# A change to a kernel

A Trainium2 kernel in raw Bass. Each change is traced through the code before it is run; then its result is given, and at the end why.

## The inputs

The reference program's inputs, by name, type and shape:

~~~text
x: float32 [8, 256, 256]
condB_t: float32 [8]
itok_B_34_63: int32 [8]
fside_Bx16xSxS_0: float32 [8, 16, 256, 256]
mask_Bx1xSxS_bk0: bool [8, 1, 256, 256]
L0_cond_W1: float32 [128, 512]
L0_cond_b1: float32 [512]
L0_cond_W2: float32 [512, 512]
L0_cond_b2: float32 [512]
L0_cond_Wsc: float32 [512, 256]
L0_cond_bsc: float32 [256]
L0_cond_Wsh: float32 [512, 256]
L0_cond_bsh: float32 [256]
L0_cond_gamma: float32 [256, 256]
L0_cond_beta: float32 [256, 256]
L0_cond_W_in: float32 [256, 256]
L0_cond_b_in: float32 [256]
L0_cond_W_out: float32 [256, 256]
L0_cond_b_out: float32 [256]
L1_cond_W_ada: float32 [256, 512]
L1_cond_b_ada: float32 [512]
L1_cond_Wq: float32 [256, 256]
L1_cond_bq: float32 [256]
L1_cond_Wk: float32 [256, 256]
L1_cond_bk: float32 [256]
L1_cond_Wv: float32 [256, 256]
L1_cond_bv: float32 [256]
L1_cond_Wo: float32 [256, 256]
L1_cond_bo: float32 [256]
L1_cond_W1: float32 [256, 1024]
L1_cond_b1: float32 [1024]
L1_cond_W2: float32 [1024, 256]
L1_cond_b2: float32 [256]
L1_cond_g2: float32 [256]
L1_cond_beta2: float32 [256]
~~~

## The kernel

This version passes the check below. Parts that the changes do not touch are left out, as marked.

~~~python
from contextlib import ExitStack
import concourse.bass as bass
from concourse import mybir
F32 = mybir.dt.float32
F32R = mybir.dt.float32r
I32 = mybir.dt.int32
U8 = mybir.dt.uint8
ALU = mybir.AluOpType
ACT = mybir.ActivationFunctionType
P = 128
B, S, D = 8, 256, 256
H, DH = 16, 16
# ... lines 13 to 15 left out
NC = D // P
NF = FF // P
NH = HID // P
GROUPS, GH = 4, 4
# ... lines 20 to 30 left out
for _name, _n in (("b1", NH), ("b2", NH), ("bsc", NC), ("bsh", NC), ("b_in", NC), ("ada", 2 * NC),
                  ("bq", NC), ("bk", NC), ("bv", NC), ("bo", NC), ("ff1", NF), ("g2", NC), ("beta2", NC)):
# ... lines 33 to 35 left out
WAT = {}
# ... lines 37 to 40 left out
CAT = {}
# ... lines 42 to 45 left out
HI, LO = range(2)
STACK = ((HI, LO, HI), (HI, HI, LO))
KROWS = 3 * DH
# ... lines 49 to 55 left out
def head_at(n):
    g, band = divmod(n, GH)
    chunk, odd = divmod(g, 2)
# ... lines 59 to 61 left out
class Chain:
    def __init__(self, sem, per, held=False):
        self.sem, self.per, self.held = sem, per, held
    def start(self, b, at=0):
        self.b, self.at = b, at
        return self
    def link(self, engine, instruction):
        self.at += 1
        assert self.at <= self.per
        instruction.then_inc(self.sem, 1)
        engine.wait_ge(self.sem, self.b * self.per + self.at)
        if self.held:
            hold(engine)
def need(engine, sem, value):
    if not isinstance(value, int) or value > 0:
        engine.wait_ge(sem, value)
def build(nc, x_tok, x_feat, cond_t, step_t, fside, mask, gbT, wmain, wcond, vecs, consts, rows, out):
    with ExitStack() as ctx:
        def sb(name, shape, dt=F32):
            return ctx.enter_context(nc.sbuf_tensor(name, shape, dt))
        def psum(name):
            return ctx.enter_context(nc.psum_tensor(name, [P, 512], F32))
        def sem(name):
            return ctx.enter_context(nc.semaphore(name))
        w = sb("w", [P, NW])
        gb = sb("gb", [P, 2, NC * S])
# ... lines 88 to 105 left out
        h1t = sb("h1t", [P, NH, B])
        h2 = sb("h2", [P, NH, B])
        half_sc = sb("half_sc", [P, NC, B])
        half_sh = sb("half_sh", [P, NC, B])
        ada = sb("ada", [P, 2 * NC, B])
        bq4 = sb("bq4", [P, NC])
        bov = sb("bov", [P, NC])
# ... lines 113 to 121 stand in the diff
        mid = sb("mid", [P, NC * S])
        mst = sb("mst", [P, 6])
        mag = sb("mag", [P, 2])
        mst2 = sb("mst2", [P, 2])
        x1 = sb("x1", [P, NC, D])
        xn = sb("xn", [P, NC * D])
        xaT = sb("xaT", [P, NC, S])
# ... lines 129 to 131 left out
        vpad = sb("vpad", [P, NC, H, 2 * DH])
        m8 = sb("m8", [P, NC * S], U8)
        maskneg = sb("maskneg", [P, NC * S])
        bias = sb("bias", [P, GROUPS, GH, NC * S])
# ... lines 136 to 140 left out
        rinvx = sb("rinvx", [P, NC, H, DH])
        room2 = sb("room2", [P, 2 * GH * NC * S + NF * S])
        probT = room2[:, 0:2 * GH * NC * S].rearrange("p (n s) -> p n s", n=2 * GH)
        fT = room2[:, 2 * GH * NC * S:].rearrange("p (m s) -> p m s", m=NF)
# ... lines 145 to 159 left out
        ln2, ln3, ln4 = (newton_buffers(f"ln{i}", n) for i, n in ((2, 1), (3, NC), (4, NC)))
# ... lines 161 to 163 left out
        M0, M1, M2 = psum("M0"), psum("M1"), psum("M2")
        def W(name):
            at, k, n = WAT[name]
            return w[:, at:at + k * n].rearrange("p (k n) -> p k n", k=k)
        def CW(name):
            at, k, n = CAT[name]
            return cw[:, at:at + k * n].rearrange("p (k n) -> p k n", k=k)
        def col(name, i=0, n=1):
            return vec[:, COLS[name][0] + i:COLS[name][0] + i + n]
        def halves(t):
            return t[:, :].rearrange("p (c n) -> p c n", c=2)
        small_loaded, weights_loaded, cond_loaded, xall_loaded = map(
            sem, ("small_loaded", "weights_loaded", "cond_loaded", "xall_loaded"))
        x_loaded, mask_loaded = sem("x_loaded"), sem("mask_loaded")
        bias_loaded = [sem(f"bias_loaded{g}") for g in range(GROUPS)]
        out_stored = sem("out_stored")
        ident_ready, zeros_ready = sem("ident_ready"), sem("zeros_ready")
        st1_ready, st1_done, var1_ready, std1_ready, angle_ready, emb_ready, embt_ready, embs_ready = map(
            sem, ("st1_ready", "st1_done", "var1_ready", "std1_ready", "angle_ready", "emb_ready",
                  "embt_ready", "embs_ready"))
        w1_done, h1_ready, h1t_ready, h1s_ready, w2_done, h2_ready, wsc_done, wada_done, bov_done, setup_ready = map(
            sem, ("w1_done", "h1_ready", "h1t_ready", "h1s_ready", "w2_done", "h2_ready", "wsc_done",
                  "wada_done", "bov_done", "setup_ready"))
        v_setup = Chain(sem("v_setup"), 64)
        bias_ready, qk_done, smax_done, exp_done, tr_done, pt_dve, pt_act = map(
            sem, ("bias_ready", "qk_done", "smax_done", "exp_done", "tr_done", "pt_dve", "pt_act"))
        pv_done = sem("pv_done")
        xb_ready, y_ready, tanh_ready, hin_ready, win_done, mid_ready = map(
            sem, ("xb_ready", "y_ready", "tanh_ready", "hin_ready", "win_done", "mid_ready"))
        mst_ready, mst_done, seed2, rs2, wout_done, x1_ready = map(
# ... lines 194 to 201 stand in the diff
        rinv_ready, rinvx_ready, r_done, r_ready, ctx_ready, wo_done, x2_ready = map(
            sem, ("rinv_ready", "rinvx_ready", "r_done", "r_ready", "ctx_ready", "wo_done", "x2_ready"))
        seed4, rs4, x2b_ready, x2n_ready, n2t_done, hT_ready = map(
            sem, ("seed4", "rs4", "x2b_ready", "x2n_ready", "n2t_done", "hT_ready"))
        ff1_done, u_ready, uth_ready, f_ready, ff2_done, out_ready = map(
            sem, ("ff1_done", "u_ready", "uth_ready", "f_ready", "ff2_done", "out_ready"))
        v_apply, v_ln2a, v_ln2b, v_ln3, v_ln4 = (
            Chain(sem(n), k) for n, k in (("v_apply", 4), ("v_ln2a", 2), ("v_ln2b", 4), ("v_ln3", 4), ("v_ln4", 4)))
        p_rs2, p_rs3, p_rs4 = (Chain(sem(n), 6, True) for n in ("p_rs2", "p_rs3", "p_rs4"))
# ... lines 211 to 223 left out
        def _(sp):
# ... lines 225 to 230 left out
            sp.dma_start(gb[:, :, :], gbT).then_inc(weights_loaded, 16)
            sp.dma_start(brow[:, :, :], rows.partition_broadcast(P)).then_inc(weights_loaded, 16)
            sp.dma_start(w[:, :], wmain).then_inc(weights_loaded, 16)
            def load_x(b):
                need(sp, xb_ready, b)
                need(sp, v_apply.sem, 4 * b - 3)
# ... lines 237 to 239 left out
            def load_bias(b, g):
                need(sp, smax_done, 16 * (b - 1) + GH * (g + 1))
                hold(sp)
                sp.dma_start(bias[:, g, :, :], fside[b, g, :, :]).then_inc(bias_loaded[g], 16)
            def restack(b, c):
                need(sp, qk_done, 16 * (b - 1) + 8 * (c + 1))
                hold(sp)
                for i in range(2):
                    for j, part in enumerate(STACK[i]):
                        sp.dma_start(
                            stack[DH * j:DH * (j + 1), i, 8 * c:8 * c + 8, :].bitcast(F32),
                            parts[i, part, :, c * S:(c + 1) * S].rearrange("(h d) s -> d h s", d=DH).bitcast(F32))\
                          .then_inc(stack_loaded[c], 16)
            def turn(b, att, proj, layer0, post):
                if proj:
                    need(sp, mask_ready, b + 1)
# ... lines 256 to 261 stand in the diff
                        sp.wait_ge(hi_ready, 2 * b + 3 + i)
                        sp.wait_ge(lo_ready, 2 * b + 3 + i)
# ... lines 264 to 270 stand in the diff
                if layer0 and not (isinstance(b, int) and b == B - 3):
                    load_x(b + 3)
                if proj:
                    load_bias(b + 1, 3)
                    restack(b + 1, 1)
                if post:
                    sp.wait_ge(out_ready, b)
# ... lines 278 to 291 left out
        def _(pool):
# ... lines 293 to 298 left out
            def rsqrt(b, chain, t, n, seeded, done):
                c = chain.start(b)
                pool.wait_ge(seeded, b + 1)
                hold(pool)
                c.link(pool, nc.gpsimd.tensor_scalar(t["n"][:, :], t["v"][:, :], -0.5, None, ALU.mult))
                r = t["s"][:, :].bitcast(F32)
                for i in range(3):
                    for j in range(n):
                        a = nc.gpsimd.tensor_scalar(t["a"][:, j:j + 1], r[:, j:j + 1], r[:, j:j + 1],
                                                    t["n"][:, j:j + 1], ALU.mult, ALU.mult)
                    c.link(pool, a)
                    for j in range(n):
                        a = nc.gpsimd.tensor_scalar(t["r"][:, j:j + 1], t["a"][:, j:j + 1], 1.5,
                                                    r[:, j:j + 1], ALU.add, ALU.mult)
                    if i < 2:
                        c.link(pool, a)
                    r = t["r"][:, :]
                a.then_inc(done, 1)
            def mask_heads(b, g, heads):
                if 0 in heads:
                    pool.wait_ge(bias_loaded[g], 16 * b + 16)
                for i in heads:
                    nc.gpsimd.tensor_tensor(bias[:, g, i, :], bias[:, g, i, :], maskneg[:, :],
                                            ALU.add).then_inc(bias_ready, 1)
            pool.wait_ge(weights_loaded, 48)
# ... lines 324 to 356 stand in the diff
            pe.wait_ge(ident_ready, 3)
            pe.wait_ge(st1_ready, 1)
            mm(pe, M1[:, 0:2 * B], mean_of[:, :], st1[:, :, :]).then_inc(st1_done, 1)
            pe.wait_ge(cond_loaded, 16)
            pe.wait_ge(emb_ready, 1)
            for m in range(NH):
                last = mm(pe, M0[:, m * B:(m + 1) * B], CW("w1")[:, 0, m * P:(m + 1) * P], emb[:, 0, :])
            last.then_inc(w1_done, 1)
            pe.wait_ge(embs_ready, 1)
            for m in range(2 * NC):
                for k in range(NC):
                    last = mm(pe, M2[:, m * B:(m + 1) * B], CW("wada")[:, k, m * P:(m + 1) * P],
# ... lines 369 to 378 left out
            for j, name in enumerate(("wsc", "wsh")):
                for m in range(NC):
                    for k in range(NH):
                        at = (j * NC + m) * B
                        last = mm(pe, M0[:, at:at + B], CW(name)[:, k, m * P:(m + 1) * P], h2[:, k, :],
# ... lines 384 to 387 left out
            for m in range(NC):
                for k in range(NC):
                    last = mm(pe, M1[:, m:m + 1], W("o")[:, k, m * P:(m + 1) * P],
                              col("bv", k), k == 0, k == NC - 1)
            last.then_inc(bov_done, 1)
            pe.wait_ge(setup_ready, 1)
            def scores(b, n):
# ... lines 395 to 397 left out
                need(pe, smax_done, 16 * b + n - 1)
# ... lines 399 to 402 left out
            def turned_out(b, n):
                by_act, count = moved(b, n)
                need(pe, pt_act if by_act else pt_dve, count)
# ... lines 406 to 413 left out
            def values(b, g):
                for n in range(GH * g, GH * (g + 1)):
                    if n + 1 == GH * (g + 1) or moved(0, n)[0] != moved(0, GH * g + GH - 1)[0]:
                        turned_out(b, n)
                pe.wait_ge(v_ready, b + 1)
                if g == 0:
                    need(pe, ctx_ready, b)
                for k in range(NC):
                    for i in range(GH):
                        h, band, c, odd = head_at(GH * g + i)
                        last = mm(pe, context[32 * band:32 * band + 32, c * S:(c + 1) * S], vpad[:, k, h, :],
                                  probT[:, (g % 2) * GH + i, k * S:(k + 1) * S],
                                  k == 0 and odd == 0, k == NC - 1 and odd == 1)
                last.then_inc(pv_done, 1)
            def features_out(bank, name, src):
                for m in range(NC):
                    for k in range(NC):
                        last = mm(pe, bank[:, m * S:(m + 1) * S], W(name)[:, k, m * P:(m + 1) * P], src[:, k, :],
                                  k == 0, k == NC - 1)
                return last
            def tokens_out(bank, name, src, add=None):
                for t in range(NC):
                    for k in range(NC):
                        last = mm(pe, bank[:, t * D:(t + 1) * D], src[:, k, t * P:(t + 1) * P], W(name)[:, k, :],
                                  k == 0, k == NC - 1)
                    if add is not None:
                        for c in range(NC):
                            last = nc.tensor.matmul(bank[:, t * D + c * P:t * D + (c + 1) * P],
                                                    add[:, c, t * P:(t + 1) * P], ident[:, :],
# ... lines 443 to 445 left out
            def turned(bank, src):
                for c in range(NC):
                    for t in range(NC):
                        last = nc.tensor.transpose(bank[:, c * S + t * P:c * S + (t + 1) * P],
                                                   src[:, t * D + c * P:t * D + (c + 1) * P], ident[:, :])
                return last
            def ff1(b, j, bank):
                pe.wait_ge(hT_ready, 2 * b)
                for i in range(2):
                    m = 2 * j + i
                    for k in range(NC):
                        last = mm(pe, bank[:, i * S:(i + 1) * S], W("ff1")[:, k, m * P:(m + 1) * P], hT[:, k, :],
                                  k == 0, k == NC - 1)
                last.then_inc(ff1_done, 1)
            def ff2(b, t, ks):
                for k in ks:
                    last = mm(pe, M1[:, t * D:(t + 1) * D], fT[:, k, t * P:(t + 1) * P], W("ff2")[:, k, :],
                              k == 0, k == NF - 1)
                return last
# ... lines 465 to 471 stand in the diff
                        for t in range(NC):
                            last = nc.tensor.transpose(
                                M2[:, c * S + t * P:c * S + (t + 1) * P],
                                rinvx[:, t, 8 * c:8 * c + 8, :].rearrange("p h d -> p (h d)"), ident[:, :])
                    last.then_inc(r_done, 1)
                if s == 2 and att:
# ... lines 478 to 487 stand in the diff
                    else:
# ... lines 489 to 528 stand in the diff
                    last = ff2(b, t, range(part * NF // 2, (part + 1) * NF // 2))
                    if s == 15:
                        last.then_inc(ff2_done, 1)
            def turn(b, att, proj, layer0, post):
                for s in range(16):
                    if att:
                        scores(b, s)
                    if s == 1 and post:
                        values(b - 1, GROUPS - 1)
                    if att and s % 4 == 1 and s > 1:
                        values(b, s // 4 - 1)
                    filler(b, s, att, proj, layer0, post)
                    if s == 0:
                        if post:
                            turn_probs(b - 1, 15)
                    elif att:
# ... lines 545 to 547 left out
        def _(act):
# ... lines 549 to 551 left out
            nc.scalar.activation(embh[:, :, :], emb[:, :, :], ACT.Tanh, scale=0.5).then_inc(embt_ready, 1)
            act.wait_ge(h1_ready, 1)
            nc.scalar.activation(h1t[:, :, :], h1[:, :, :], ACT.Tanh, scale=0.5).then_inc(h1t_ready, 1)
            act.wait_ge(var1_ready, 1)
            nc.scalar.activation(rstd1[:, :], var1[:, :], ACT.Sqrt).then_inc(std1_ready, 1)
            def exps(b, n):
                h = head_at(n)[0]
                act.wait_ge(smax_done, 16 * b + n + 1)
                need(act, tr_done, 16 * b + n - 1)
                if n == 0:
                    need(act, rinv_ready, b)
                for t in range(NC):
                    last = nc.scalar.activation(prob[:, n % 2, t, :], sneg[:, n % 2, t, :], ACT.Exp,
                                                bias=negmax[:, t, h:h + 1], scale=-1.0,
                                                accum_out=rsum[:, t, h:h + 1])
                last.then_inc(exp_done, 1)
# ... lines 568 to 574 stand in the diff
                    act.wait_ge(r_done, b)
                    need(act, ctx_ready, b - 1)
                    nc.scalar.activation(rbc[:, :], M2[:, :], ACT.Copy).then_inc(r_ready, 1)
                if s == 2 and att:
                    act.wait_ge(v_done, b + 1)
                    need(act, pv_done, 4 * b)
                    for odd in range(2):
                        src = M1[:, :].rearrange("p (t h o d) -> p t h o d", t=NC, o=2, d=DH)
# ... lines 583 to 601 stand in the diff
                        act.wait_ge(xres_ready, 2 * b + 2)
                    for c in range(NC):
# ... lines 604 to 634 stand in the diff
                    for i in range(2):
                        m = 2 * j + i
                        nc.scalar.activation(uT[:, m, :], bank[:, i * S:(i + 1) * S], ACT.Identity,
                                             bias=col("ff1", m)).then_inc(u_ready, 1)
                    act.wait_ge(u_ready, 8 * b - 8 + 2 * (j + 1))
                    nc.scalar.activation(uth[:, 2 * j:2 * j + 2, :], uT[:, 2 * j:2 * j + 2, :], ACT.Tanh,
                                         scale=0.5 * 1.702).then_inc(uth_ready, 1)
            def move(b, n):
                act.wait_ge(tr_done, 16 * b + n + 1)
                need(act, pv_done, 4 * b + n // GH - 1)
                nc.scalar.activation(probT[:, n % 8, :], trans[n % 2][:, :], ACT.Copy).then_inc(pt_act, 1)
            def turn(b, att, proj, layer0, post):
                for s in range(16):
                    if att:
                        exps(b, s)
                    if att and s - 1 in ACT_MOVES:
                        move(b, s - 1)
                    filler(b, s, att, proj, layer0, post)
# ... lines 653 to 655 left out
        def _(dve):
# ... lines 657 to 661 left out
            c.link(dve, last)
            for i in range(B):
                last = v.bn_aggr(bna[:, i, :], bns[:, i, :])
            c.link(dve, last)
            v.tensor_copy(st1[:, 0, :], bna[:, :, 0])
            c.link(dve, v.tensor_tensor(st1[:, 1, :], bna[:, :, 0], bna[:, :, 0], ALU.mult))
            v.tensor_tensor(st1[:, 1, :], st1[:, 1, :], bna[:, :, 1], ALU.add).then_inc(st1_ready, 1)
            dve.wait_ge(small_loaded, 64)
            v.tensor_scalar(tb[:, :], tb[:, :], 5000.0, None, ALU.mult)
            c.link(dve, v.tensor_copy(angle[:, 2, :], tsi[:, :]))
            c.link(dve, v.tensor_scalar(angle[:, 2, :], angle[:, 2, :], 0.01, 4000.0, ALU.mult, ALU.mult))
            v.tensor_scalar(angle[:, 0, :], tb[:, :], cst[:, C_F0:C_F0 + 1], None, ALU.mult)
            v.tensor_scalar(angle[:, 1, :], angle[:, 2, :], cst[:, C_F1:C_F1 + 1], None, ALU.mult)
            c.link(dve, v.tensor_scalar(angle[:, 2, :], angle[:, 2, :], cst[:, C_F1:C_F1 + 1], None, ALU.mult))
            v.tensor_scalar(turns[:, 0, :], angle[:, 0, :], 1 / TURN, cst[:, C_T0:C_T0 + 1], ALU.mult, ALU.add)
            v.tensor_scalar(turns[:, 1, :], angle[:, 1, :], 1 / TURN, None, ALU.mult)
            c.link(dve, v.tensor_scalar(turns[:, 2, :], angle[:, 2, :], 1 / TURN, 0.25, ALU.mult, ALU.add))
            c.link(dve, v.tensor_scalar(turns[:, :, :], turns[:, :, :], MAGIC, None, ALU.add))
            c.link(dve, v.tensor_scalar(turns[:, :, :], turns[:, :, :], MAGIC, None, ALU.subtract))
            for part in (TURN1, TURN2, TURN3):
                c.link(dve, v.scalar_tensor_tensor(out=angle[:, :, :], in0=turns[:, :, :], scalar=-part,
                                                   in1=angle[:, :, :], op0=ALU.mult, op1=ALU.add))
            v.tensor_scalar(angle[:, 0, :], angle[:, 0, :], cst[:, C_O0:C_O0 + 1], None, ALU.add)
            c.link(dve, v.tensor_scalar(angle[:, 2, :], angle[:, 2, :], TURN / 4, None, ALU.add))
            v.tensor_scalar(angle[:, :, :], angle[:, :, :], ARC, -ARC, ALU.min, ALU.max).then_inc(angle_ready, 1)
            def silu(t, x):
                c.link(dve, v.scalar_tensor_tensor(out=x, in0=t, scalar=1.0, in1=x, op0=ALU.add, op1=ALU.mult))
                return v.tensor_scalar(x, x, 0.5, None, ALU.mult)
            def plus_col(o, x, name, n):
                return v.tensor_tensor(o, x, col(name, 0, n).unsqueeze(2).to_broadcast([P, n, B]), ALU.add)
            def small(bank, at, n):
                return bank[:, at * B:(at + n) * B].rearrange("p (m b) -> p m b", b=B)
            dve.wait_ge(w1_done, 1)
            plus_col(h1[:, :, :], small(M0, 0, NH), "b1", NH).then_inc(h1_ready, 1)
            dve.wait_ge(embt_ready, 1)
            c.link(dve, v.scalar_tensor_tensor(out=embh[:, :, :], in0=embh[:, :, :], scalar=1.0,
                                               in1=emb[:, :, :], op0=ALU.add, op1=ALU.mult))
            v.tensor_scalar(embh[:, :, :], embh[:, :, :], 0.5, None, ALU.mult).then_inc(embs_ready, 1)
            dve.wait_ge(st1_done, 1)
            c.link(dve, v.tensor_copy(mean1[:, :], M1[:, 0:B]))
            c.link(dve, v.tensor_tensor(var1[:, :], mean1[:, :], mean1[:, :], ALU.mult))
            c.link(dve, v.scalar_tensor_tensor(out=var1[:, :], in0=var1[:, :], scalar=-1.0, in1=M1[:, B:2 * B],
                                               op0=ALU.mult, op1=ALU.add))
            v.tensor_scalar(var1[:, :], var1[:, :], EPS, None, ALU.add).then_inc(var1_ready, 1)
            dve.wait_ge(h1t_ready, 1)
            silu(h1t[:, :, :], h1[:, :, :]).then_inc(h1s_ready, 1)
            dve.wait_ge(wada_done, 1)
            c.link(dve, plus_col(ada[:, :, :], small(M2, 0, 2 * NC), "ada", 2 * NC))
            v.tensor_scalar(ada[:, 0:NC, :], ada[:, 0:NC, :], 1.0, None, ALU.add)
            v.tensor_scalar(bq4[:, :], col("bq", 0, NC), DH ** -0.5, None, ALU.mult)
            dve.wait_ge(w2_done, 1)
            plus_col(h2[:, :, :], small(M1, 0, NH), "b2", NH).then_inc(h2_ready, 1)
            dve.wait_ge(std1_ready, 1)
# ... lines 715 to 720 stand in the diff
            v.tensor_scalar(half_sc[:, :, :], half_sc[:, :, :], 0.5, None, ALU.mult)
            c.link(dve, v.tensor_scalar(half_sh[:, :, :], half_sh[:, :, :], 0.5, None, ALU.mult))
            dve.wait_ge(bov_done, 1)
            v.tensor_tensor(bov[:, :], M1[:, 0:NC], col("bo", 0, NC), ALU.add)\
             .then_inc(setup_ready, 1)
            def softmax_max(b, n):
                h = head_at(n)[0]
                dve.wait_ge(qk_done, 16 * b + n + 1)
                dve.wait_ge(bias_ready, 16 * b + n + 1)
                need(dve, exp_done, 16 * b + n - 1)
                for t in range(NC):
                    if t == 0:
                        hold(dve)
                    last = v.tensor_tensor_reduce(
                        out=sneg[:, n % 2, t, :], in0=score[n % 2][:, t * S:(t + 1) * S],
                        in1=bias[:, n // GH, n % GH, t * S:(t + 1) * S], scale=-1.0, scalar=HUGE,
                        op0=ALU.add, op1=ALU.min, accum_out=negmax[:, t, h:h + 1])
                last.then_inc(smax_done, 1)
            def probs_out(b, n):
                dve.wait_ge(tr_done, 16 * b + n + 1)
                need(dve, pv_done, 4 * b + n // GH - 1)
# ... lines 742 to 751 stand in the diff
                                           half_sc[:, m, bass.ds(b, 1)], half_sh[:, m, bass.ds(b, 1)],
                                           ALU.mult, ALU.add)
                last.then_inc(y_ready, 1)
            def silu_out(b, k):
                dve.wait_ge(tanh_ready, 2 * b + 1 + k)
                if k == 0:
# ... lines 758 to 764 stand in the diff
                                            ALU.arith_shift_right))
                v.tensor_scalar(t["s"][:, :], t["h"][:, :], -1.0, SEED, ALU.mult, ALU.add).then_inc(seeded, 1)
            def token_stats(b, chain, t, x, seeded):
                c = chain.start(b)
                for i in range(NC):
                    last = v.bn_stats(t["bs"][:, i, :], x[:, i, :])
                c.link(dve, last)
# ... lines 772 to 774 left out
                c.link(dve, last)
                c.link(dve, v.tensor_scalar(t["v"][:, :], t["ba"][:, :, 1], EPS, None, ALU.add))
                seed(b, c, t, seeded)
            def token_norm(o, x, t):
                for i in range(NC):
                    last = v.tensor_scalar(o[:, i * D:(i + 1) * D], x[:, i, :], t["ba"][:, i, 0:1],
                                           t["r"][:, i:i + 1], ALU.subtract, ALU.mult)
                return last
            def before(b, s, att, proj, layer0, post):
                n2 = b + 2
                if s == 0 and post:
                    dve.wait_ge(exp_done, 16 * b)
                    v.reciprocal(rinv[:, :, :], rsum[:, :, :]).then_inc(rinv_ready, 1)
                    dve.wait_ge(rinv_ready, b)
                    need(dve, r_done, b - 1)
                    v.tensor_copy(rinvx[:, :, :, :], rinv[:, :, :].unsqueeze(3).to_broadcast([P, NC, H, DH]))\
                     .then_inc(rinvx_ready, 1)
                if s == 2 and post:
# ... lines 793 to 812 stand in the diff
                    dve.wait_ge(x1_ready, n2 + 1)
# ... lines 814 to 823 stand in the diff
                    hold(dve)
                    c.link(dve, v.bn_aggr(ln2["ba"][:, 0, :], mst[:, :]))
                    v.tensor_copy(mag[:, 0:1], ln2["ba"][:, 0, 0:1])
# ... lines 827 to 833 stand in the diff
                    c.link(dve, v.scalar_tensor_tensor(out=ln2["a"][:, :], in0=mst2[:, 0:1], scalar=mst2[:, 0:1],
# ... lines 835 to 855 stand in the diff
                if s == 15 and post:
                    dve.wait_ge(ff2_done, b)
                    dve.wait_ge(x2b_ready, b)
                    need(dve, out_stored, 16 * (b - 1))
                    v.tensor_tensor(outt[:, :], M1[:, :], x2b[:, :], ALU.add).then_inc(out_ready, 1)
            def turn(b, att, proj, layer0, post):
                for s in range(16):
                    if att:
                        softmax_max(b, s)
                    before(b, s, att, proj, layer0, post)
                    if s == 0:
                        if post:
                            probs_out(b - 1, 15)
                    elif att and s - 1 not in ACT_MOVES:
                        probs_out(b, s - 1)
                    after(b, s, att, proj, layer0, post)
            turns_of_the_loop(dve, turn)
def kernel(**inputs):
# ... lines 874 to 891 left out
    fside = a["fside_Bx16xSxS_0"][:, order].reshape(B, GROUPS, GH, NC, P, S).transpose(0, 1, 4, 2, 3, 5)
    l0, l1 = "L0_cond_", "L1_cond_"
    arrays = {
# ... lines 895 to 898 left out
        "fside": fside.reshape(B, GROUPS, P, GH, NC * S),
# ... lines 900 to 905 left out
        "vecs": np.concatenate([columns(a[n]) for n in (
            l0 + "b1", l0 + "b2", l0 + "bsc", l0 + "bsh", l0 + "b_in", l1 + "b_ada", l1 + "bq", l1 + "bk",
# ... lines 908 to 922 left out
~~~

## The check

Each version is built for the chip and then run in the instruction-level simulator with its race detector on. The run must end, and the outputs must be finite and agree with the reference within bounds. A version can fail by a data race, a semaphore race, a deadlock, NaN or inf, wrong values, a read of memory that it has not written, or a refusal by the build. The simulator fills memory that was never written with NaN and refuses most reads of bytes that still belong to an earlier tile. The race detector takes semaphore waits and drains, with what follows from them, as order. Queue order serves between TensorE's matmuls and transposes, except in the row-tile case below; on another engine it does not order a compute instruction's write after an earlier compute instruction's read, whatever the distance. It also counts as data races, when nothing orders them, two engines on one PSUM bank and 32-partition quadrant, reads included; two matmuls from different row tiles of one tiling mode into one bank and quadrant; and two Pool instructions in which different Q7 cores both read or both write the same 16 partitions, the cores being counted from each operand's start partition. A wait on an engine's compute instruction covers its earlier compute instructions. Most reads of SBUF or PSUM bytes last written under another tensor's name are refused, padding included.

## Change 1, to the kernel above

~~~diff
--- before.py
+++ after.py
@@ -113,9 +113,8 @@
         xt = sb("xt", [P, NC * D])
         xf = sb("xf", [P, NC * S])
         xb = sb("xb", [P, NC * D])
-        lnw = sb("lnw", [P, 2, NC * S])
-        lna, lny = lnw[:, 0, :], lnw[:, 1, :]
-        qk_full = lnw
+        lna = sb("lna", [P, NC * S])
+        lny = sb("lny", [P, NC * S])
         qk_part = sb("qk_part", [P, 2, 2, NC * S], F32R)
         lnt = sb("lnt", [P, NC * S])
         hin = sb("hin", [P, NC * S])
@@ -194,8 +193,8 @@
             sem, ("mst_ready", "mst_done", "seed2", "rs2", "wout_done", "x1_ready"))
         seed3, rs3, xn_ready, nt_done, xaT_ready, xres_ready = map(
             sem, ("seed3", "rs3", "xn_ready", "nt_done", "xaT_ready", "xres_ready"))
-        q_done, k_done, v_done, full_ready, hi_ready, lo_ready, parts_stored, stack_loaded0, stack_loaded1, v_ready = map(
-            sem, ("q_done", "k_done", "v_done", "full_ready", "hi_ready", "lo_ready", "parts_stored",
+        q_done, k_done, v_done, hi_ready, lo_ready, parts_stored, stack_loaded0, stack_loaded1, v_ready = map(
+            sem, ("q_done", "k_done", "v_done", "hi_ready", "lo_ready", "parts_stored",
                   "stack_loaded0", "stack_loaded1", "v_ready"))
         stack_loaded = (stack_loaded0, stack_loaded1)
         mask_ready, mask_read = sem("mask_ready"), sem("mask_read")
@@ -256,6 +255,7 @@
                     hold(sp)
                     sp.dma_start(m8[:, :], mask[b + 1, :, :]).then_inc(mask_loaded, 16)
                     load_bias(b + 1, 0)
+                    load_bias(b + 1, 1)
                     for c in range(2):
                         need(sp, stack_loaded[c], 96 * b + 96)
                     for i in range(2):
@@ -264,7 +264,6 @@
                         hold(sp)
                         sp.dma_start(parts[i, :, :, :].rearrange("a p n -> p a n").bitcast(F32),
                                      qk_part[:, i, :, :].bitcast(F32)).then_inc(parts_stored, 16)
-                    load_bias(b + 1, 1)
                     sp.wait_ge(parts_stored, 32 * b + 64)
                     restack(b + 1, 0)
                     load_bias(b + 1, 2)
@@ -324,33 +323,34 @@
             def turn(b, att, proj, layer0, post):
                 n1, n2 = b + 1, b + 2
                 if att:
-                    mask_heads(b, 3, (0, 1))
+                    for g in (2, 3):
+                        mask_heads(b, g, range(GH))
                 if post:
                     rsqrt(b - 1, p_rs4, ln4, NC, seed4, rs4)
+                if layer0:
+                    rsqrt(n2, p_rs2, ln2, 1, seed2, rs2)
+                if post:
                     need(pool, out_ready, b - 1)
                     nc.gpsimd.tensor_tensor(halves(x2b), x2[:, :, :],
                                             brow[:, R_FF2, :].unsqueeze(1).to_broadcast([P, NC, D]),
                                             ALU.add).then_inc(x2b_ready, 1)
-                if layer0:
-                    rsqrt(n2, p_rs2, ln2, 1, seed2, rs2)
-                if att:
-                    mask_heads(b, 3, (2, 3))
                 if layer0:
                     need(pool, x1_ready, n2)
                     pool.wait_ge(x_loaded, 32 * n2 + 32)
                     nc.gpsimd.tensor_tensor(halves(xb), halves(xt),
                                             brow[:, R_OUT, :].unsqueeze(1).to_broadcast([P, NC, D]),
                                             ALU.add).then_inc(xb_ready, 1)
-                if layer0:
-                    rsqrt(n2, p_rs3, ln3, NC, seed3, rs3)
                 if proj:
                     pool.wait_ge(mask_loaded, 16 * n1 + 16)
                     need(pool, bias_ready, 16 * n1)
                     hold(pool)
                     nc.gpsimd.tensor_scalar(maskneg[:, :], m8[:, :], MASKED, None, ALU.mult).then_inc(mask_ready, 1)
                     pool.wait_ge(mask_ready, n1 + 1)
-                    for g in range(3):
-                        mask_heads(n1, g, range(GH))
+                    mask_heads(n1, 0, range(GH))
+                if layer0:
+                    rsqrt(n2, p_rs3, ln3, NC, seed3, rs3)
+                if proj:
+                    mask_heads(n1, 1, range(GH))
             turns_of_the_loop(pool, turn)
         @block.tensor
         def _(pe):
@@ -465,7 +465,7 @@
             def filler(b, s, att, proj, layer0, post):
                 n1, n2 = b + 1, b + 2
                 if s == 1 and post:
-                    need(pe, full_ready, 4 * b + 4 if att else 0)
+                    need(pe, lo_ready, 2 * b + 2 if att else 0)
                     need(pe, u_ready, 8 * b - 8)
                     pe.wait_ge(rinvx_ready, b)
                     for c in range(NC):
@@ -478,10 +478,11 @@
                     need(pe, out_ready, b - 1)
                     pe.wait_ge(xaT_ready, 2 * b + 2)
                     tokens_out(M1, "v", xaT).then_inc(v_done, 1)
-                if s == 3 and proj:
-                    pe.wait_ge(xn_ready, n1 + 1)
-                    turned(M0, xn).then_inc(nt_done, 1)
-                if s == 3 and post:
+                if s == 3 and layer0:
+                    pe.wait_ge(hin_ready, 2 * n2 + 1)
+                    need(pe, x1_ready, n2)
+                    features_out(M0, "in", halves(hin)).then_inc(win_done, 1)
+                if s == 4 and post:
                     pe.wait_ge(ctx_ready, b)
                     if att:
                         pe.wait_ge(v_ready, b + 1)
@@ -489,40 +490,41 @@
                         pe.wait_ge(out_ready, b - 1)
                     pe.wait_ge(xres_ready, 2 * b)
                     tokens_out(M1, "o", ctxT, xres).then_inc(wo_done, 1)
-                if s == 4 and layer0:
-                    pe.wait_ge(hin_ready, 2 * n2 + 1)
-                    need(pe, xaT_ready, 2 * n1 + 2 if proj else 0)
-                    features_out(M0, "in", halves(hin)).then_inc(win_done, 1)
-                if s == 5 and proj:
-                    pe.wait_ge(xaT_ready, 2 * n1 + 2)
-                    need(pe, full_ready, 4 * n1)
-                    need(pe, r_ready, b)
-                    need(pe, u_ready, 8 * b - 8)
-                    features_out(M2, "q", xaT).then_inc(q_done, 1)
-                if s == 6 and layer0:
+                if s == 5 and layer0:
                     pe.wait_ge(mst_ready, n2 + 1)
                     pe.wait_ge(mid_ready, 2 * n2 + 2)
                     mm(pe, M0[:, 0:2], mean_of[:, :], mag[:, :]).then_inc(mst_done, 1)
                 if s == 6 and proj:
-                    pe.wait_ge(full_ready, 4 * n1 + 2)
+                    pe.wait_ge(xn_ready, n1 + 1)
+                    if layer0:
+                        pe.wait_ge(v_ln2b.sem, 4 * n2 + 1)
+                    turned(M0, xn).then_inc(nt_done, 1)
+                if s == 7 and proj:
+                    pe.wait_ge(xaT_ready, 2 * n1 + 2)
+                    need(pe, lo_ready, 2 * n1)
+                    need(pe, r_ready, b)
+                    need(pe, u_ready, 8 * b - 8)
+                    features_out(M2, "q", xaT).then_inc(q_done, 1)
+                if s == 8 and proj:
+                    pe.wait_ge(lo_ready, 2 * n1 + 1)
                     features_out(M2, "k", xaT).then_inc(k_done, 1)
-                if s == 7 and post:
+                if s == 8 and post:
                     pe.wait_ge(x2n_ready, b)
                     turned(M1, x2n).then_inc(n2t_done, 1)
-                if s == 10 and layer0:
+                if s == 11 and layer0:
                     pe.wait_ge(hin_ready, 2 * n2 + 2)
                     pe.wait_ge(v_ln2b.sem, 4 * n2 + 1)
+                    need(pe, xaT_ready, 2 * n1 + 2 if proj else 0)
                     tokens_out(M0, "out", halves(hin)).then_inc(wout_done, 1)
-                if s in (8, 9, 10, 11) and post:
-                    j = s - 8
+                if s in (9, 10, 11, 12) and post:
+                    j = s - 9
                     if j == 1:
-                        need(pe, full_ready, 4 * n1 + 4 if proj else 0)
+                        need(pe, lo_ready, 2 * n1 + 2 if proj else 0)
                         pe.wait_ge(r_ready, b)
                     if j >= 2:
                         pe.wait_ge(u_ready, 8 * b - 8 + 2 * (j - 1))
                     ff1(b, j, (M1, M2)[j % 2])
-                if s in (12, 13, 14, 15) and post:
-                    t, part = divmod(s - 12, 2)
+                for t, part in {13: ((0, 0),), 14: ((0, 1), (1, 0)), 15: ((1, 1),)}.get(s, ()) if post else ():
                     if t == 0:
                         pe.wait_ge(f_ready, 4 * b - 2 + 2 * part)
                     pe.wait_ge(u_ready, 8 * b - 2)
@@ -568,7 +570,7 @@
             def tanh_of(b, k):
                 act.wait_ge(y_ready, 2 * b + 1 + k)
                 need(act, hin_ready, 2 * b + k)
-                nc.scalar.activation(lnt[:, :], lny, ACT.Tanh).then_inc(tanh_ready, 1)
+                nc.scalar.activation(lnt[:, :], lny[:, :], ACT.Tanh).then_inc(tanh_ready, 1)
             def filler(b, s, att, proj, layer0, post):
                 n1, n2 = b + 1, b + 2
                 if s == 1 and post:
@@ -583,19 +585,19 @@
                         dst = vpad[:, :, :, odd * DH:(odd + 1) * DH].rearrange("p t (h o) d -> p t h o d", o=2)
                         last = nc.scalar.activation(dst[:, :, :, odd, :], src[:, :, :, odd, :], ACT.Copy)
                     last.then_inc(v_ready, 1)
-                if s == 3 and layer0:
+                if s == 1 and layer0:
                     tanh_of(n2, 0)
-                if s == 3 and post:
+                if s == 4 and post:
                     act.wait_ge(wo_done, b)
                     need(act, x2b_ready, b - 1)
                     nc.scalar.activation(x2[:, :, :], halves(M1), ACT.Copy).then_inc(x2_ready, 1)
-                if s == 3 and att:
+                if s == 4 and att:
                     act.wait_ge(xaT_ready, 2 * b + 2)
                     need(act, wo_done, b)
                     for c in range(NC):
                         nc.scalar.activation(xres[:, c, :], xaT[:, c, :], ACT.Identity,
                                              bias=bov[:, c:c + 1]).then_inc(xres_ready, 1)
-                if s == 3 and proj:
+                if s == 6 and proj:
                     act.wait_ge(nt_done, n1 + 1)
                     if att:
                         act.wait_ge(v_done, b + 1)
@@ -604,31 +606,29 @@
                         at = ada[:, NC + c, bass.ds(n1, 1)]
                         nc.scalar.activation(xaT[:, c, :], M0[:, c * S:(c + 1) * S], ACT.Identity,
                                              bias=at, scale=ada[:, c, bass.ds(n1, 1)]).then_inc(xaT_ready, 1)
-                if s == 4 and layer0:
+                if s == 3 and layer0:
                     act.wait_ge(win_done, n2 + 1)
                     for m in range(NC):
                         nc.scalar.activation(mid[:, m * S:(m + 1) * S], M0[:, m * S:(m + 1) * S], ACT.Identity,
                                              bias=col("b_in", m)).then_inc(mid_ready, 1)
-                if s in (5, 6) and proj:
-                    i = s - 5
+                if s in (7, 8) and proj:
+                    i = s - 7
                     act.wait_ge((q_done, k_done)[i], n1 + 1)
-                    act.wait_ge(hin_ready, 2 * n2 + 1 if layer0 else 2 * n1 + 2)
+                    need(act, parts_stored, 32 * n1)
+                    need(act, lo_ready, 2 * n1)
                     for c in range(NC):
-                        nc.scalar.activation(qk_full[:, i, c * S:(c + 1) * S], M2[:, c * S:(c + 1) * S],
-                                             ACT.Identity, bias=bq4[:, c:c + 1] if i == 0 else col("bk", c),
-                                             scale=DH ** -0.5 if i == 0 else 1.0).then_inc(full_ready, 1)
-                    act.wait_ge(full_ready, 4 * n1 + 2 + 2 * i)
-                    need(act, parts_stored, 32 * n1)
-                    nc.scalar.activation(qk_part[:, i, HI, :], qk_full[:, i, :], ACT.Copy).then_inc(hi_ready, 1)
-                if s == 8 and layer0:
+                        last = nc.scalar.activation(qk_part[:, i, HI, c * S:(c + 1) * S], M2[:, c * S:(c + 1) * S],
+                                                    ACT.Identity, bias=bq4[:, c:c + 1] if i == 0 else col("bk", c))
+                    last.then_inc(hi_ready, 1)
+                if s == 9 and layer0:
                     tanh_of(n2, 1)
-                if s == 7 and post:
+                if s == 8 and post:
                     act.wait_ge(n2t_done, b)
                     for c in range(NC):
                         nc.scalar.activation(hT[:, c, :], M1[:, c * S:(c + 1) * S], ACT.Identity,
                                              bias=col("beta2", c), scale=col("g2", c)).then_inc(hT_ready, 1)
-                if s in (8, 9, 10, 11) and post:
-                    j = s - 8
+                if s in (9, 10, 11, 12) and post:
+                    j = s - 9
                     act.wait_ge(ff1_done, 4 * b - 4 + j + 1)
                     bank = (M1, M2)[j % 2]
                     need(act, f_ready, 4 * (b - 1))
@@ -715,6 +715,7 @@
             v.reciprocal(rstd1[:, :], rstd1[:, :])
             dve.wait_ge(weights_loaded, 48)
             v.tensor_scalar(W("ff2"), W("ff2"), 0.5, None, ALU.mult)
+            v.tensor_scalar(W("q"), W("q"), DH ** -0.5, None, ALU.mult)
             dve.wait_ge(wsc_done, 1)
             plus_col(half_sc[:, :, :], small(M0, 0, NC), "bsc", NC)
             c.link(dve, plus_col(half_sh[:, :, :], small(M0, NC, NC), "bsh", NC))
@@ -742,10 +743,10 @@
                 v.tensor_copy(probT[:, n % 8, :], trans[n % 2][:, :]).then_inc(pt_dve, 1)
             def apply(b, k, src, mean, rstd):
                 c = v_apply.start(b, 2 * k)
-                need(dve, lo_ready, 2 * b - 2 * (k == 0))
-                c.link(dve, v.scalar_tensor_tensor(out=lna, in0=src, scalar=mean, in1=gb[:, 0, :],
+                need(dve, hin_ready, 2 * b + k)
+                c.link(dve, v.scalar_tensor_tensor(out=lna[:, :], in0=src, scalar=mean, in1=gb[:, 0, :],
                                                    op0=ALU.subtract, op1=ALU.mult))
-                c.link(dve, v.scalar_tensor_tensor(out=lna, in0=lna, scalar=rstd, in1=gb[:, 1, :],
+                c.link(dve, v.scalar_tensor_tensor(out=lna[:, :], in0=lna[:, :], scalar=rstd, in1=gb[:, 1, :],
                                                    op0=ALU.mult, op1=ALU.add))
                 for m in range(NC):
                     last = v.tensor_scalar(lny[:, m * S:(m + 1) * S], lna[:, m * S:(m + 1) * S],
@@ -758,7 +759,7 @@
                     need(dve, wout_done, b)
                 else:
                     dve.wait_ge(win_done, b + 1)
-                v.scalar_tensor_tensor(out=hin[:, :], in0=lnt[:, :], scalar=1.0, in1=lny,
+                v.scalar_tensor_tensor(out=hin[:, :], in0=lnt[:, :], scalar=1.0, in1=lny[:, :],
                                        op0=ALU.add, op1=ALU.mult).then_inc(hin_ready, 1)
             def seed(b, c, t, seeded):
                 c.link(dve, v.tensor_scalar(t["h"][:, :], t["v"][:, :].bitcast(I32), 1, None,
@@ -793,20 +794,20 @@
                     dve.wait_ge(pv_done, 4 * b)
                     dve.wait_ge(r_ready, b)
                     v.tensor_tensor(ctxT[:, :, :], halves(context), halves(rbc), ALU.mult).then_inc(ctx_ready, 1)
-                if s == 4 and layer0:
+                if s == 2 and layer0:
                     silu_out(n2, 0)
-                if s == 4 and post:
+                if s == 5 and post:
                     dve.wait_ge(x2_ready, b)
                     token_stats(b - 1, v_ln4, ln4, x2, seed4)
-                if s == 6 and post:
+                if s == 8 and post:
                     dve.wait_ge(rs4, b)
                     token_norm(x2n, x2, ln4).then_inc(x2n_ready, 1)
                 if s == 8 and layer0:
                     dve.wait_ge(rs2, n2 + 1)
                     apply(n2, 1, mid[:, :], mst2[:, 0:1], ln2["r"][:, 0:1])
-                if s == 9 and layer0:
+                if s == 10 and layer0:
                     silu_out(n2, 1)
-                if s == 11 and layer0:
+                if s == 12 and layer0:
                     dve.wait_ge(wout_done, n2 + 1)
                     dve.wait_ge(xb_ready, n2 + 1)
                     v.tensor_tensor(x1[:, :, :], halves(M0), halves(xb), ALU.add).then_inc(x1_ready, 1)
@@ -814,10 +815,10 @@
                     token_stats(n2, v_ln3, ln3, x1, seed3)
             def after(b, s, att, proj, layer0, post):
                 n1, n2 = b + 1, b + 2
-                if s == 2 and layer0:
+                if s == 0 and layer0:
                     dve.wait_ge(x_loaded, 32 * n2 + 32)
                     apply(n2, 0, xf[:, :], mean1[:, bass.ds(n2, 1)], rstd1[:, bass.ds(n2, 1)])
-                if s == 5 and layer0:
+                if s == 4 and layer0:
                     c = v_ln2a.start(n2)
                     dve.wait_ge(mid_ready, 2 * n2 + 2)
                     c.link(dve, v.bn_stats(mst[:, :], mid[:, :]))
@@ -827,7 +828,7 @@
                     v.scalar_tensor_tensor(out=mag[:, 1:2], in0=ln2["ba"][:, 0, 0:1], scalar=ln2["ba"][:, 0, 0:1],
                                            in1=ln2["ba"][:, 0, 1:2], op0=ALU.mult, op1=ALU.add)\
                      .then_inc(mst_ready, 1)
-                if s == 6 and layer0:
+                if s == 5 and layer0:
                     c = v_ln2b.start(n2)
                     dve.wait_ge(mst_done, n2 + 1)
                     c.link(dve, v.tensor_copy(mst2[:, :], M0[:, 0:2]))
@@ -835,21 +836,26 @@
                                                        in1=mst2[:, 1:2], op0=ALU.mult, op1=ALU.subtract))
                     c.link(dve, v.tensor_scalar(ln2["v"][:, :], ln2["a"][:, :], -1.0, EPS, ALU.mult, ALU.add))
                     seed(n2, c, ln2, seed2)
-                if s in (6, 7) and proj:
-                    i = s - 6
+                if s in (8, 9) and proj:
+                    i = s - 8
                     dve.wait_ge(hi_ready, 2 * n1 + 1 + i)
                     need(dve, parts_stored, 32 * n1)
-                    v.tensor_tensor(qk_part[:, i, LO, :], qk_full[:, i, :], qk_part[:, i, HI, :].bitcast(F32),
-                                    ALU.subtract).then_inc(lo_ready, 1)
-                if s in (9, 10, 11, 12) and post:
-                    j = s - 9
+                    for c in range(NC):
+                        at = slice(c * S, (c + 1) * S)
+                        last = v.scalar_tensor_tensor(out=qk_part[:, i, LO, at], in0=M2[:, at],
+                                                      scalar=bq4[:, c:c + 1] if i == 0 else col("bk", c),
+                                                      in1=qk_part[:, i, HI, at].bitcast(F32),
+                                                      op0=ALU.add, op1=ALU.subtract)
+                    last.then_inc(lo_ready, 1)
+                if s in (10, 11, 12, 13) and post:
+                    j = s - 10
                     dve.wait_ge(uth_ready, 4 * b - 4 + j + 1)
                     if j == 0:
                         need(dve, ff2_done, b - 1)
                     v.scalar_tensor_tensor(out=fT[:, 2 * j:2 * j + 2, :], in0=uth[:, 2 * j:2 * j + 2, :],
                                            scalar=1.0, in1=uT[:, 2 * j:2 * j + 2, :], op0=ALU.add,
                                            op1=ALU.mult).then_inc(f_ready, 1)
-                if s == 13 and layer0:
+                if s == 15 and layer0:
                     dve.wait_ge(rs3, n2 + 1)
                     need(dve, nt_done, n2)
                     token_norm(xn, x1, ln3).then_inc(xn_ready, 1)
~~~

### Trace

1. Hunks in order.
   - `lnw` is split into `lna` and `lny`; `qk_full` goes.
   - `full_ready` is removed.
   - SP: `load_bias(b+1,1)` moves ahead of the parts stores.
   - Pool: masking is regrouped and the `rsqrt` calls reordered.
   - PE: "in" goes to s=3, `wo` to 4, the mean matmul to 5, `nt` to 6, q to 7, k to 8, "out" to 11, ff1 to 9–12, ff2 to 13–15. Banks M0, M1 and M2 are involved.
   - ACT: the same fillers move; HI comes straight from M2.
   - DVE setup: `W("q")` is scaled. `apply` waits on `hin_ready`. LO reads M2. Slots move.

2. Scaling of q. `v.tensor_scalar(W("q"), W("q"), DH ** -0.5, ...)` follows `dve.wait_ge(weights_loaded, 48)`. It precedes the DVE instruction that increments `setup_ready`, and PE waits on that before its turns. `bq4` carries the same 0.25, and ACT drops its `scale`. The value is unchanged.

3. Is LO legal, and is HI complete? `in0=M2[:, at]` is the only PSUM tensor input; the scalar is a `[P,1]` column and `in1` is SBUF. The Trainium skill's PSUM page allows VectorE one PSUM tensor input. `hi_ready` is on the second ACT instruction, which covers the first. DVE waits `2*n1+1+i`: for n1=0, 1 then 2. HI rewrites wait `parts_stored` 32*n1 and `lo_ready` 2*n1, so both readers of the old HI are closed.

4. M2 order. q waits `lo_ready` 2*n1, `r_ready` b and `u_ready` 8b-8. k waits `lo_ready` 2*n1+1, so ACT and DVE have finished with q. ff1 j=1 waits 2*n1+2. The reciprocal transposes at s=1 wait 2*b+2. No two engines meet in that bank.

5. M0 order. "in" waits `x1_ready` n2, which covers the last M0 read of the previous turn. The mean matmul waits `mid_ready` 2*n2+2. `nt` waits `v_ln2b.sem` 4*n2+1, the increment on `tensor_copy(mst2, M0[:, 0:2])`. "out" waits `xaT_ready` 2*n1+2, so ACT has read the turned tile. Closed.

6. M1 order. v is read before `wo` by `v_ready`. The x2n transpose waits `x2n_ready`, which follows ACT's x2 read. ff1 j=0 waits `hT_ready` 2b. ff2 waits `u_ready` 8b-2, which covers j=2. The map runs (0,0), (0,1), (1,0), (1,1): column half 0 finishes before half 1 starts, so clearing bits breaks no open sum. Part 1 at s=14 waits `f_ready` 4b, produced by DVE at s=13.

7. `lny` and `lnt`. `apply(b,k)` waits `hin_ready` 2b+k, the count of earlier silu outputs, each of which waited for the tanh that reads `lny`. For b=0 these are 0 and 1. `xaT` rewrites at s=6 wait `v_done` b+1 and `xres_ready` 2b+2. `x1` is rewritten after `wout_done`, and PE reaches that only past its `xn_ready` wait at s=6.

8. Pool and SP. Masks run in groups 0, 1 in turn b-1 and 2, 3 in turn b, so `bias_ready` rises 16b+1 to 16b+16 in head order. `maskneg` is rewritten after `bias_ready` 16*n1, which covers its last readers. `load_bias(b+1,1)` waits `smax_done` 16b+8, inside turn b, and nothing before it needs the later parts stores. `rs3` stands behind group 0 of the next batch, whose load asks only `smax_done` 16b+4. No cycle there.

9. Can the moved PE waits be met by DVE in time? DVE's turn is `softmax_max(b, s)`, `before`, then `probs_out(b, s - 1)` when `s - 1 not in ACT_MOVES`, then `after`. PE's turn is `scores`, values, `filler`, and then, after the filler, the probability turn. The s=0 branch shows `turn_probs(b - 1, 15)`; the `elif att` body is left out, but it stands after the filler too. So anything in DVE `after(b,s)` can stand behind PE work issued after `filler(b,s)`.
   - s=5 mean: `mst_ready` from `after(4)`; one step apart, met.
   - s=6 `nt`: `v_ln2b` from `after(5)`; met.
   - s=10 j=1: `lo_ready` 2*n1+2 from `after(9)`; met.
   - s=13: `f_ready` 4b-2 from `after(11)`; met.

10. s=8 k: `pe.wait_ge(lo_ready, 2 * n1 + 1)` needs q's LO, from `if s in (8, 9) and proj` in `after(b,8)`: the same step. Take b=0, n1=1: PE in `filler(0,8)` waits for `lo_ready` 3. DVE at s=8 passes `softmax_max(0,8)` and `before`, then `probs_out(0,7)` has `dve.wait_ge(tr_done, 16 * b + n + 1)`, that is 8. The eighth transpose of that batch belongs to head 7, which the pattern puts on PE at s=8 after the filler. PE waits for DVE and DVE for PE.

11. Does anything break that cycle? Only head 7 in `ACT_MOVES`: then DVE skips `probs_out` and ACT's `move(0,7)` waits instead, after q's HI was issued at s=7. The list is in a left-out line. The old k waited `full_ready` 4*n1+2, made by ACT at s=5 for PE at s=6, so the old code never depended on that membership. With att false (turns -2 and -1) no `probs_out` runs, so the first turn with both att and proj is where it would stop.

12. Weighing. Races, bank use, values and storage close on printed waits. The open place is the same-step wait of k on q's LO. By DVE's printed default path for a head it stalls at the first turn with both att and proj; it is spared only if the unseen list gives head 7 to ACT. The forecast is a hang, with the uncertainty of that list.

Verdict before the run: it deadlocks (chance of passing: 45 in 100).

### Result

The version deadlocked.

~~~text
DeadlockException: Deadlock detected!
simulate(): machine quiescent with 22 timeline(s) still parked — deadlock:
  Core 0: PE waits for DVE, DVE waits for PE.
  The program has branches, so an instruction said to be still to come may never run.
  Core 0: PE is stuck at I-1064 (Matmult, kernel.py:211): lo_ready (Sem162) is 2 and must be >= 3. DVE I-3240 (TensorScalarPtr, kernel.py:845) would add 1, but comes 3 instructions after I-3236, where DVE is stuck; 5 more instructions would add to it.
  Core 0: DVE is stuck at I-3236 (TensorCopy, kernel.py:743): tr_done (Sem136) is 7 and must be >= 8. PE I-1073 (Matmult, kernel.py:411) would add 1, but comes 8 instructions after I-1064, where PE is stuck; 56 more instructions would add to it.
  Core 0: ACT is stuck at I-2334 (EventSemaphore, just before kernel.py:620): k_done (Sem159) is 1 and must be >= 2. PE I-1067 (Matmult, kernel.py:211) would add 1, but comes 3 instructions after I-1064, where PE is stuck; 2 more instructions would add to it.
  Core 0: PL is stuck at I-538 (EventSemaphore, just before kernel.
~~~

## Trying a fix

Step 10 found it. PE's `lo_ready` (2, needs 3) is its k wait; DVE's `tr_done` (7, needs 8) is `probs_out(0,7)`, ahead of the LO in `after(0,8)`. ACT's `k_done` (1, needs 2) follows. The PL line is cut. LO must precede `probs_out`, so it belongs in `before`.

~~~diff
--- before.py
+++ after.py
@@ -783,5 +783,5 @@
                 return last
             def before(b, s, att, proj, layer0, post):
-                n2 = b + 2
+                n1, n2 = b + 1, b + 2
                 if s == 0 and post:
                     dve.wait_ge(exp_done, 16 * b)
@@ -800,4 +800,15 @@
                     dve.wait_ge(x2_ready, b)
                     token_stats(b - 1, v_ln4, ln4, x2, seed4)
+                if s in (8, 9) and proj:
+                    i = s - 8
+                    dve.wait_ge(hi_ready, 2 * n1 + 1 + i)
+                    need(dve, parts_stored, 32 * n1)
+                    for c in range(NC):
+                        at = slice(c * S, (c + 1) * S)
+                        last = v.scalar_tensor_tensor(out=qk_part[:, i, LO, at], in0=M2[:, at],
+                                                      scalar=bq4[:, c:c + 1] if i == 0 else col("bk", c),
+                                                      in1=qk_part[:, i, HI, at].bitcast(F32),
+                                                      op0=ALU.add, op1=ALU.subtract)
+                    last.then_inc(lo_ready, 1)
                 if s == 8 and post:
                     dve.wait_ge(rs4, b)
@@ -837,15 +848,4 @@
                     c.link(dve, v.tensor_scalar(ln2["v"][:, :], ln2["a"][:, :], -1.0, EPS, ALU.mult, ALU.add))
                     seed(n2, c, ln2, seed2)
-                if s in (8, 9) and proj:
-                    i = s - 8
-                    dve.wait_ge(hi_ready, 2 * n1 + 1 + i)
-                    need(dve, parts_stored, 32 * n1)
-                    for c in range(NC):
-                        at = slice(c * S, (c + 1) * S)
-                        last = v.scalar_tensor_tensor(out=qk_part[:, i, LO, at], in0=M2[:, at],
-                                                      scalar=bq4[:, c:c + 1] if i == 0 else col("bk", c),
-                                                      in1=qk_part[:, i, HI, at].bitcast(F32),
-                                                      op0=ALU.add, op1=ALU.subtract)
-                    last.then_inc(lo_ready, 1)
                 if s in (10, 11, 12, 13) and post:
                     j = s - 10
~~~

Before `probs_out(b,7)`, DVE needs only q's HI, which ACT issues at s=7 after `q_done`. PE can then pass k and transpose head 7. K's LO at s=9 needs ACT's s=8 filler, which needs `k_done`, so it closes too. Counts, operands and M2 waits stay as they were, and no space is added. The remaining risk is a later fault in the moved schedule or in the left-out lines, since the run stopped early. Chance of passing: 83 in 100.

The patched version passed the check.

The run confirms that moving LO ahead of `probs_out` cures the deadlock; it was not run on a chip. "LO must precede `probs_out`" is too strong: k and what follows it could start a slot later instead. The rest of the change stays, but `probs_out` for head 7, and for head 8 if the unseen list leaves it to DVE, now stands behind LO's `hi_ready` and `parts_stored` waits. "DVE needs only q's HI" leaves out that second wait, and the `rs4` and `rs2` waits that `before` at s=8 also puts ahead of `probs_out` where `post` and `layer0` hold. K's LO had no same-step wait, and moving it was not tested alone.

## Why change 1 failed

The rule is that of in-order queues: a wait can end only if the instruction that raises its semaphore does not stand behind one that needs work the waiting engine issues later. Before the change k waited `full_ready` for 4 * n1 + 2, raised by ACT at s = 5, and needed no DVE step of its own slot. The waits stand in the instruction streams, so a chip would hang as well; the Trainium skill's page "Debugging Trainium Hangs" names unsatisfiable semaphore waits as a cause.

The trace in hindsight. The forecast before the first run was right, and step 10 decided it. Two things there rested on left-out lines: the place of the eighth head's transposes, inferred from the s = 0 branch, and `ACT_MOVES`, left open in step 11. The message settles both: the transpose still to come stands after the k projection on PE, and DVE itself is at the `tensor_copy`, so head 7 is not ACT's. The waits that steps 5 and 6 name are printed. The patched version meets no hang or reported race with the M2 reads of steps 3 and 4 in place.

To carry over. When a wait in a software-pipelined turn is moved or given another engine's signal, or its producer is moved, check whether the producer stands in its queue behind a wait for work that the waiting engine issues only after its own wait, in the same slot or a later one.
